# A change to a kernel

A Trainium2 kernel in raw Bass. Each change is traced through the code before it is run; then its result is given, and at the end why.

## The inputs

From the reference program:

~~~python
kernel_name = 'mk_flamingo_gated_d2_seqx_r4_70f2af'
~~~

The reference program's inputs, by name, type and shape:

~~~text
x: float32 [4, 512, 256]
ctx_1024: float32 [4, 64, 256]
mask_1x1xSxS2_ik0: int32 [1, 1, 512, 64]
g_xattn: float32 [2]
g_ffn: float32 [2]
L0_xattn_Wq: float32 [256, 256]
L0_xattn_Wk: float32 [256, 256]
L0_xattn_Wv: float32 [256, 256]
L0_xattn_Wo: float32 [256, 256]
L0_ffn_Wr: float32 [256, 8]
L0_ffn_br: float32 [8]
L0_ffn_W1: float32 [8, 256, 1024]
L0_ffn_b1: float32 [8, 1024]
L0_ffn_W2: float32 [8, 1024, 512]
L0_ffn_b2: float32 [8, 512]
L0_ffn_W3: float32 [8, 512, 256]
L0_ffn_b3: float32 [8, 256]
L1_xattn_Wq_w: float32 [256, 256]
L1_xattn_Wq_b: float32 [256]
L1_xattn_Wk_w: float32 [256, 256]
L1_xattn_Wk_b: float32 [256]
L1_xattn_Wv_w: float32 [256, 256]
L1_xattn_Wv_b: float32 [256]
L1_xattn_Wo_w: float32 [256, 256]
L1_xattn_Wo_b: float32 [256]
L1_ffn_gate_w: float32 [2, 256]
L1_ffn_w1: float32 [2, 256, 1024]
L1_ffn_b1: float32 [2, 1024]
L1_ffn_w2: float32 [2, 1024, 256]
L1_ffn_b2: float32 [2, 256]
L1_ffn_sw1: float32 [256, 1024]
L1_ffn_sb1: float32 [1024]
L1_ffn_sw2: float32 [1024, 256]
L1_ffn_sb2: float32 [256]
~~~

## The kernel

This version passes the check below. Parts that the changes do not touch are left out, as marked.

~~~python
import numpy as np
from contextlib import ExitStack
import concourse.bass as bass
from concourse import mybir
F32 = mybir.dt.float32
F32R = mybir.dt.float32r
BF16 = mybir.dt.bfloat16
I32 = mybir.dt.int32
ALU = mybir.AluOpType
ACT = mybir.ActivationFunctionType
AX = mybir.AxisListType
B, S, D = 4, 512, 256
# ... lines 13 to 15 left out
P = 128
# ... lines 17 to 23 left out
E1, FH = 2, 1024
M1, M2, MH = F1 // P, F2 // P, FH // P
SLOT = 256
HALVES = SLOT // P
SLOTS0 = T // SLOT + E0 - 1
SLOTS1 = T // SLOT + E1 - 1
# ... lines 30 to 35 left out
def f32(ap):
    return ap.bitcast(F32)
# ... lines 38 to 56 left out
        link(nc.vector.scalar_tensor_tensor(out=rstd, in0=tmp, scalar=1.5, in1=rstd, op0=ALU.add, op1=ALU.mult))
    return nc.vector.scalar_tensor_tensor(out=shift, in0=mv[:, :, 0], scalar=-1.0, in1=rstd, op0=ALU.mult, op1=ALU.mult)
def attention_phase(nc, k, L, io):
    soft = L == 1
    E = E1 if soft else E0
    ctx = ExitStack()
    with ctx:
        def sb(name, shape, dt=F32):
            return ctx.enter_context(nc.sbuf_tensor(f"{name}_{L}", shape, dt))
        def sem(name):
            return ctx.enter_context(nc.semaphore(f"{name}_{L}"))
        w_raw, ctx_raw = k["w_raw"], k["ctx_raw"]
# ... lines 69 to 128 left out
        def _(sp):
            if not soft:
                sp.dma_start(k["x"][:, 0:TB, :], io["x"][0]).then_inc(x_ld[0], 16)
                sp.dma_start(ctx_raw[:], io["ctx"]).then_inc(k["ctx_ld"], 16)
                sp.dma_start(w_raw[:], io["wa"][L]).then_inc(k["wa_ld"], 16)
                for b in range(1, B):
                    sp.dma_start(k["x"][:, b * TB:(b + 1) * TB, :], io["x"][b]).then_inc(x_ld[b], 16)
                sp.dma_start(k["g_raw"][:], io["g"]).then_inc(g_ld, 16)
                sp.dma_start(br[:], io["br"]).then_inc(c_ld, 16)
                sp.dma_start(rw[:], io["rw"][L]).then_inc(c_ld, 16)
                sp.wait_ge(z_ok, 1)
                sp.wait_ge(x_ld[B - 1], 32)
                nz = 0
                for scratch in ("xs0", "ys0", "xs1", "ys1"):
                    rows = k[scratch].shape[0]
                    for a in range(0, rows, 1024):
                        n = min(1024, rows - a)
                        sp.dma_start(k[scratch][a:a + n, :].rearrange("(p r) d -> p (r d)", p=P),
                                     k["zeros"][:, 0:n // P * D]).then_inc(z_st, 16)
                        nz += 16
                sp.wait_ge(z_st, nz)
            else:
                sp.wait_ge(vz0, 1)
                sp.dma_start(bo[0:1, :], io["bo"]).then_inc(c_ld, 16)
                for dst, src in ((bq, "bq"), (bk, "bk"), (bv, "bv"), (mask_i, "mask")):
                    sp.dma_start(dst[:], io[src]).then_inc(c_ld, 16)
                sp.dma_start(rw[:], io["rw"][L]).then_inc(c_ld, 16)
                sp.wait_ge(wl_ok, 4)
                for h in range(2):
                    sp.dma_start(k["staging"][:, h], io["fw"][0, E1, :, h * FH:(h + 1) * FH]).then_inc(k["fw_ld"][h], 16)
        @block.gpsimd
        def _(pool):
            if soft:
# ... lines 162 to 172 left out
                for n in range(NT + 1):
                    if n < NT:
                        pool.wait_ge(mx_ok, n + 1)
                        nc.gpsimd.tensor_tensor(sc[:, n % 3], sc[:, n % 3], top[:, n % 2, :, None].to_broadcast([P, HEADS, KEYS]),
                                                ALU.subtract).then_inc(sub_ok, 1)
                        if n % TB == 1 and n // TB + 3 < B:
                            gather(n // TB + 3)
                    if n:
                        pool.wait_ge(sum_ok, n)
                        nc.gpsimd.tensor_tensor(sc[:, (n - 1) % 3], sc[:, (n - 1) % 3],
                                                rden[:, (n - 1) % 2, :, None].to_broadcast([P, HEADS, KEYS]), ALU.mult).then_inc(nm_ok, 1)
# ... lines 184 to 201 left out
        def _(act):
            act.wait_ge(k["ctx_ld"], 16)
            nc.scalar.activation(ctx_hi[:], ctx_raw[:, :, :, None, :].to_broadcast([P, C, B, 2, KEYS]), ACT.Copy).then_inc(ctxh_ok, 1)
            act.wait_ge(k["wa_ld"], 16 * (L + 1))
            for w in range(4):
                nc.scalar.activation(w_hi[:, w], w_raw[:, w], ACT.Copy).then_inc(wh_ok, 1)
# ... lines 208 to 329 left out
        def _(dve):
            chain = [0]
            def link(ins):
                chain[0] += 1
                ins.then_inc(dve_chain, 1)
                dve.wait_ge(dve_chain, chain[0])
# ... lines 336 to 351 left out
            def input_lo(b, th, tl):
                dve.wait_ge(th, b + 1)
                nc.vector.tensor_tensor(k["xT_lo"][:, :, b * S:(b + 1) * S], ps[:, 0:2, :],
                                        f32(k["xT_hi"][:, :, b * S:(b + 1) * S]), ALU.subtract).then_inc(tl, 1)
            def q_lo(b):
                dve.wait_ge(qh_ok, b + 1)
                if soft:
                    for m in range(C):
                        last = nc.vector.scalar_tensor_tensor(out=qT_lo[:, b % 2, m], in0=ps[:, 2 + m, :], scalar=bq[:, m:m + 1],
                                                              in1=f32(qT_hi[:, b % 2, m]), op0=ALU.add, op1=ALU.subtract)
                else:
                    last = nc.vector.tensor_tensor(qT_lo[:, b % 2], ps[:, 2:4, :], f32(qT_hi[:, b % 2]), ALU.subtract)
                last.then_inc(ql_ok, 1)
            def output_parts(b, c):
# ... lines 366 to 369 left out
                nc.vector.tensor_tensor(oT_lo[:, c], ps[:, 6 + c, :], f32(oT_hi[:, c]), ALU.subtract).then_inc(ol_ok, 1)
# ... lines 371 to 385 left out
            def logits(b):
# ... lines 387 to 390 left out
                else:
                    last = nc.vector.tensor_tensor(k["lg0"][:, b * TB:(b + 1) * TB, :], lg, br[:, None, :].to_broadcast([P, TB, E]), ALU.add)
                last.then_inc(lg_ok, 1)
            def weights_lo(w):
                dve.wait_ge(wh_ok, w + 1)
                nc.vector.tensor_tensor(w_lo[:, w], w_raw[:, w], f32(w_hi[:, w]), ALU.subtract).then_inc(wl_ok, 1)
            def spread_lo(c):
                for h in range(HPC):
                    dve.wait_ge(kzh_ok, c * HPC + h + 1)
                    nc.vector.scalar_tensor_tensor(out=kz_lo[:, :, c, h * KEYS:(h + 1) * KEYS],
                                                   in0=kT[:, c, :].rearrange("p (b n) -> p b n", b=B), scalar=k["head_rows"][:, h:h + 1],
                                                   in1=f32(kz_hi[:, :, c, h * KEYS:(h + 1) * KEYS]),
                                                   op0=ALU.mult, op1=ALU.subtract).then_inc(kzl_ok, 1)
            dve.wait_ge(ctxh_ok, 1)
            nc.vector.tensor_tensor(ctx_lo[:].rearrange("p c b t n -> p (c b) t n"),
                                    ctx_raw[:].rearrange("p c b n -> p (c b) n")[:, :, None, :].to_broadcast([P, C * B, 2, KEYS]),
                                    f32(ctx_hi[:].rearrange("p c b t n -> p (c b) t n")), ALU.subtract).then_inc(ctxl_ok, 1)
# ... lines 408 to 428 left out
            if soft:
# ... lines 430 to 432 left out
                nc.vector.tensor_tensor(rw_lo[:], rw[:], f32(rw_hi[:]), ALU.subtract).then_inc(rw_ok, 1)
                nc.vector.tensor_tensor(bo_lo[:], bo[:], f32(bo_hi[:]), ALU.subtract).then_inc(rw_ok, 1)
                nc.vector.tensor_copy(ones_r[:].rearrange("p (a n) -> p a n", a=2), cap[:, 0:1, :].to_broadcast([P, 2, KEYS])).then_inc(rw_ok, 1)
# ... lines 436 to 462 left out
            else:
                for n in range(TICKS):
                    b, r = divmod(n, TB)
                    if n < NT:
# ... lines 467 to 469 left out
                        nc.vector.scalar_tensor_tensor(out=sc[:, n % 3], in0=ps[:, 6:8, :].rearrange("p c (h n) -> p (c h) n", h=HPC), scalar=MASKED,
                                                       in1=cap[:, r, None, :].to_broadcast([P, HEADS, KEYS]),
# ... lines 472 to 495 left out
                    if r == 3:
                        if b + 2 < B:
                            input_lo(b + 2, th1_ok, tl1_ok)
                        if 0 <= b - 1 < B:
                            dve.wait_ge(oh_ok, b)
                            nc.vector.tensor_tensor(oT_lo[:], ps[:, 2:4, :], f32(oT_hi[:]), ALU.subtract).then_inc(ol_ok, 1)
# ... lines 502 to 690 left out
                        if b >= 2:
                            pe.wait_ge(y_used, b - 1)
                        if b >= 3:
                            pe.wait_ge(lg_ok, b - 2)
                        input_T(b + 2)
                    if r == 3 and 0 <= b - 2 < B:
                        pe.wait_ge(tl1_ok, min(b + 3, B))
                        pe.wait_ge(y_used, b - 1)
                        if b >= 3:
                            pe.wait_ge(lg_ok, b - 2)
                        rows_T(b - 2)
class Routing:
    def __init__(self, pool, act, dve, pe, meta_ok, pos_ok):
        self.pool, self.act, self.dve, self.pe = pool, act, dve, pe
        self.meta_ok, self.pos_ok = meta_ok, pos_ok
def routing_steps(nc, k, L, sb, sem):
    E = E1 if L else E0
    lg, pos, meta, xs = (k[f"{n}{L}"] for n in ("lg", "pos", "meta", "xs"))
    top = sb("top", [P, NT])
    eq = sb("eq", [P, NT, E])
    rank = sb("rank", [P, E])
    oh = sb("oh", [P, NT, E])
    oh_b = sb("oh_b", [P, NT, E], BF16)
    tot = sb("tot", [P, E, NT])
    inside = sb("inside", [P, E, NT])
    upto = sb("upto", [P, E, NT])
    step = sb("step", [P, T // SLOT])
    over = sb("over", [P, E, T // SLOT])
    slots = sb("slots", [P, E])
    some = sb("some", [P, E])
    ends = sb("ends", [P, E + 1])
    seen = sb("seen", [P, E + 1])
    ones = sb("ones", [P, E])
    word = sb("word", [P, E])
    place = sb("place", [P, NT, E])
    posf = sb("posf", [P, NT])
    chain_s, consts, oh_ok, pre_ok, pos_ok, scat, meta_ok = (
        sem(n) for n in ("r_chain", "consts", "oh_ok", "pre_ok", "pos_ok", "scat", "meta_ok"))
# ... lines 729 to 735 stand in the diff
            nc.gpsimd.memset(step[:, j:j + 1], float(j * SLOT)).then_inc(consts, 1)
        nc.gpsimd.memset(ones[:], 1.0).then_inc(consts, 1)
        nc.gpsimd.memset(ends[:, 0:1], 0.0).then_inc(consts, 1)
        nc.gpsimd.memset(seen[:, 0:1], 0.0).then_inc(consts, 1)
        nc.gpsimd.memset(meta[:], 0).then_inc(consts, 1)
# ... lines 741 to 746 stand in the diff
                                    in_=k["xn"][:, t, :], in_offset=None).then_inc(scat, 16)
        pool.wait_ge(scat, 16 * NT)
    def on_act(act):
        if L:
            act.wait_ge(exp_step, 1)
            nc.scalar.activation(eq[:], eq[:], ACT.Exp).then_inc(exp_step, 1)
    def on_dve(dve, between=lambda step: None):
        chain = [0]
        def link(ins):
            chain[0] += 1
            ins.then_inc(chain_s, 1)
            dve.wait_ge(chain_s, chain[0])
        def first_best(src):
            link(nc.vector.tensor_reduce(top[:], src, AX.X, ALU.max))
            link(nc.vector.tensor_tensor(eq[:], src, top[:, :, None].to_broadcast([P, NT, E]), ALU.is_ge))
            link(nc.vector.tensor_tensor(eq[:], eq[:], rank[:, None, :].to_broadcast([P, NT, E]), ALU.mult))
            link(nc.vector.tensor_reduce(top[:], eq[:], AX.X, ALU.max))
            link(nc.vector.tensor_tensor(oh[:], eq[:], top[:, :, None].to_broadcast([P, NT, E]), ALU.is_ge))
        dve.wait_ge(consts, E + T // SLOT + 6)
        if L:
            link(nc.vector.tensor_reduce(top[:], lg[:], AX.X, ALU.max))
            nc.vector.tensor_tensor(eq[:], lg[:], top[:, :, None].to_broadcast([P, NT, E]), ALU.subtract).then_inc(exp_step, 1)
            dve.wait_ge(exp_step, 2)
            link(nc.vector.tensor_copy(lg[:], eq[:]))
        first_best(lg[:])
        nc.vector.tensor_copy(oh_b[:], oh[:]).then_inc(oh_ok, 1)
        between(0)
        dve.wait_ge(pre_ok, 1)
        link(nc.vector.tensor_copy(tot[:], ps[:, 1, 0:NT * E].rearrange("p (t e) -> p e t", e=E)))
        link(nc.vector.tensor_tensor_scan(upto[:].rearrange("p e t -> p (e t)"), inside[:].rearrange("p e t -> p (e t)"),
                                          tot[:].rearrange("p e t -> p (e t)"), 0.0, ALU.mult, ALU.add))
        link(nc.vector.tensor_tensor(over[:], upto[:, :, NT - 1:NT].to_broadcast([P, E, T // SLOT]),
                                     step[:, None, :].to_broadcast([P, E, T // SLOT]), ALU.is_gt))
        link(nc.vector.tensor_reduce(slots[:], over[:], AX.X, ALU.add))
        link(nc.vector.tensor_scalar(some[:], slots[:], 0.0, None, ALU.is_gt))
        link(nc.vector.tensor_tensor_scan(ends[:, 1:E + 1], ones[:], slots[:], 0.0, ALU.mult, ALU.add))
        link(nc.vector.tensor_tensor_scan(seen[:, 1:E + 1], ones[:], some[:], 0.0, ALU.mult, ALU.add))
        link(nc.vector.scalar_tensor_tensor(out=word[:], in0=ends[:, 1:E + 1], scalar=float(1 << BITS), in1=ends[:, 0:E],
                                            op0=ALU.mult, op1=ALU.add))
        link(nc.vector.scalar_tensor_tensor(out=word[:], in0=seen[:, 0:E], scalar=float(1 << 2 * BITS), in1=word[:],
                                            op0=ALU.mult, op1=ALU.add))
# ... lines 788 to 790 left out
        link(nc.vector.tensor_tensor(tot[:], upto[:], tot[:], ALU.subtract))
        link(nc.vector.tensor_scalar(slots[:], ends[:, 0:E], float(SLOT), float(0 if L else SLOT), ALU.mult, ALU.add))
        link(nc.vector.tensor_tensor(tot[:], tot[:], slots[:, :, None].to_broadcast([P, E, NT]), ALU.add))
# ... lines 794 to 797 left out
        nc.vector.tensor_copy(pos[:], posf[:]).then_inc(pos_ok, 1)
# ... lines 799 to 803 left out
    return Routing(on_pool, on_act, on_dve, on_pe, meta_ok, pos_ok)
def slots_of(nc, eng, meta, e, most):
    word = eng.value_load(meta[0:1, bass.ds(e, 1)], min_val=0, max_val=(((E0 << BITS) + most) << BITS) + most)
    why = "the table is built with these bounds"
    n0 = nc.s_assert_within(eng.snap(word & ((1 << BITS) - 1)), 0, most - 1, skip_runtime_bounds_check_because=why)
    n1 = nc.s_assert_within(eng.snap((word >> BITS) & ((1 << BITS) - 1)), 0, most, skip_runtime_bounds_check_because=why)
    v = nc.s_assert_within(eng.snap(word >> 2 * BITS), 0, E0, skip_runtime_bounds_check_because=why)
    return n0, n1, v
def experts_phase(nc, k, io):
    BL = M1 + M2
    ctx = ExitStack()
    with ctx:
        def sb(name, shape, dt=F32):
            return ctx.enter_context(nc.sbuf_tensor(f"e_{name}", shape, dt))
        def sem(name):
            return ctx.enter_context(nc.semaphore(f"e_{name}"))
        w1_raw, w2_raw, w3_raw = sb("w1_raw", [P, M1, C, P]), sb("w2_raw", [P, M2, M1, P]), sb("w3_raw", [P, M2, D])
        w1_hi, w2_hi, w3_hi = sb("w1_hi", [P, M1, C, P], F32R), sb("w2_hi", [P, M2, M1, P], F32R), sb("w3_hi", [P, M2, D], F32R)
        w1_lo, w2_lo, w3_lo = sb("w1_lo", [P, M1, C, P], F32R), sb("w2_lo", [P, M2, M1, P], F32R), sb("w3_lo", [P, M2, D], F32R)
        W1Q = 4
        Q1 = M1 // W1Q
        W2_AT = (3, 6, M1, M1 + 1)
        W3_AT = M1 + 2
        w2_ld = [sem(f"w2_ld{h}") for h in range(2)]
        b12, b3e = sb("b12", [P, E0 * BL]), sb("b3e", [P, D])
        b3_ld, zero_ok = sem("b3_ld"), sem("zero_ok")
        warm = sb("warm", [P, 2])
        be = sb("be", [P, BL])
        be_ok = sem("be_ok")
        xg = sb("xg", [P, HALVES, D])
        gT_hi, gT_lo = sb("gT_hi", [P, C, SLOT], F32R), sb("gT_lo", [P, C, SLOT], F32R)
        h32 = sb("h32", [P, 2, SLOT])
        h_hi, h_lo = sb("h_hi", [P, BL, SLOT], F32R), sb("h_lo", [P, BL, SLOT], F32R)
        yo = sb("yo", [P, HALVES, D])
        b_ld, w1_ld, w3_ld, xg_ld, y_st = (sem(n) for n in ("b_ld", "w1_ld", "w3_ld", "xg_ld", "y_st"))
        w1h_ok, w1l_ok, w2h_ok, w2l_ok, w3h_ok, w3l_ok = (sem(n) for n in ("w1h_ok", "w1l_ok", "w2h_ok", "w2l_ok", "w3h_ok", "w3l_ok"))
        gt_done, gh_ok, gl_ok, hb_done = (sem(n) for n in ("gt_done", "gh_ok", "gl_ok", "hb_done"))
        gelu_ok, hh_ok, hl_ok, y_done, y_used = (sem(n) for n in ("gelu_ok", "hh_ok", "hl_ok", "y_done", "y_used"))
        ps, meta, xs, ys = k["ps"], k["meta0"], k["xs0"], k["ys0"]
        route = routing_steps(nc, k, 0, sb, sem)
        block = ctx.enter_context(nc.Block())
# ... lines 845 to 851 stand in the diff
                with sp.If(n0 < n1):
                    sp.wait_ge(w1l_ok, v * W1Q + 1)
                    sp.dma_start(w1_raw[:], io["W1"][bass.ds(e * P, P)]).then_inc(w1_ld, 16)
                    for h in range(2):
                        sp.wait_ge(w2l_ok, v * M2 + (h + 1) * M2 // 2)
                        cols = slice(h * M2 // 2, (h + 1) * M2 // 2)
                        sp.dma_start(w2_raw[:, cols], io["W2"][bass.ds(e * P, P), cols]).then_inc(w2_ld[h], 16)
# ... lines 859 to 864 stand in the diff
                return scratch[bass.ds((s + 1) * SLOT, SLOT), :].rearrange("(t p) d -> p t d", p=P)
            def slot(s, e=None):
                pool.wait_ge(gt_done, s + 1)
                pool.dma_start(xg[:], rows_of(xs, s + 1)).then_inc(xg_ld, 16)
                pool.wait_ge(y_used, HALVES * s + HALVES)
# ... lines 870 to 879 stand in the diff
            pool.wait_ge(route.meta_ok, 2)
            with pool.Fori(0, E0) as e:
                n0, n1, v = slots_of(nc, pool, meta, e, SLOTS0)
                with pool.If(n0 < n1):
                    slot(n0, e)
                    with pool.If(n0 + 1 < n1):
                        with pool.Fori(n0 + 1, n1) as s:
                            slot(s)
                    pool.end_ifs()
                pool.end_ifs()
            pool.wait_ge(y_used, HALVES * n1 + HALVES)
            pool.dma_start(rows_of(ys, n1 - 1), yo[:]).then_inc(y_st, 16)
            pool.wait_ge(y_st, n1 * 16 + 32)
        @block.scalar
        def _(act):
            def slot(s, v=None):
                for m in range(BL):
                    act.wait_ge(hb_done, s * BL + m + 2)
                    act.wait_ge(hl_ok, s * BL + m + 1)
                    nc.scalar.activation(h32[:, m % 2], ps[:, 2 + m % 2, 0:SLOT], ACT.Gelu, bias=be[:, m:m + 1]).then_inc(gelu_ok, 1)
                    if v is not None and m in W2_AT:
                        i = W2_AT.index(m)
                        if i % 2 == 0:
                            act.wait_ge(w2_ld[i // 2], 16 * v + 16)
                        nc.scalar.activation(w2_hi[:, i], w2_raw[:, i], ACT.Copy).then_inc(w2h_ok, 1)
                    if v is not None and m == W3_AT:
                        act.wait_ge(w3_ld, 16 * v + 16)
                        act.wait_ge(y_done, (s + 1) * HALVES + 1)
                        nc.scalar.activation(w3_hi[:], w3_raw[:], ACT.Copy).then_inc(w3h_ok, 1)
                    if m == M1 - 1:
                        transposed(s + 1)
            def transposed(s):
                act.wait_ge(gt_done, s + 1)
                nc.scalar.activation(gT_hi[:], ps[:, 0, :].rearrange("p (c n) -> p c n", c=C), ACT.Copy).then_inc(gh_ok, 1)
            act.sem_inc(gelu_ok, 2)
            act.wait_ge(zero_ok, 1)
            act.wait_ge(route.meta_ok, 2)
            with act.Fori(0, E0) as e:
                n0, n1, v = slots_of(nc, act, meta, e, SLOTS0)
                with act.If(n0 < n1):
                    nc.scalar.activation(warm[:, 1:2], warm[:, 0:1], ACT.Gelu)
# ... lines 921 to 936 left out
        def _(dve):
            def transposed(s):
                dve.wait_ge(gh_ok, s + 1)
                nc.vector.tensor_tensor(gT_lo[:], ps[:, 0, :].rearrange("p (c n) -> p c n", c=C), f32(gT_hi[:]),
                                        ALU.subtract).then_inc(gl_ok, 1)
            def finish(s, loads):
                dve.wait_ge(b3_ld, 16 * loads)
                dve.wait_ge(y_st, 16 * s + 16)
                for t in range(HALVES):
                    dve.wait_ge(y_done, HALVES * s + t + 2)
                    nc.vector.tensor_tensor(yo[:, t], ps[:, 4 + t, 0:D], b3e[:], ALU.add).then_inc(y_used, 1)
            def slot(s, v, first):
                for m in range(BL):
# ... lines 950 to 953 left out
                    nc.vector.tensor_tensor(h_lo[:, m], h32[:, m % 2], f32(h_hi[:, m]), ALU.subtract).then_inc(hl_ok, 1)
                    if m == 1:
                        finish(s, v + 1 if first else v + 2)
                    if first and m in W2_AT:
                        i = W2_AT.index(m)
                        dve.wait_ge(w2h_ok, v * M2 + i + 1)
                        nc.vector.tensor_tensor(w2_lo[:, i], w2_raw[:, i], f32(w2_hi[:, i]), ALU.subtract).then_inc(w2l_ok, 1)
                    if first and m == W3_AT:
                        dve.wait_ge(w3h_ok, v + 1)
                        nc.vector.tensor_tensor(w3_lo[:], w3_raw[:], f32(w3_hi[:]), ALU.subtract).then_inc(w3l_ok, 1)
# ... lines 964 to 967 left out
            route.dve(dve)
            dve.wait_ge(b_ld, 16)
            with dve.Fori(0, E0) as e:
                n0, n1, v = slots_of(nc, dve, meta, e, SLOTS0)
                with dve.If(n0 < n1):
                    dve.wait_ge(gelu_ok, n0 * BL + 2)
                    nc.vector.tensor_copy(be[:], b12[:, bass.ds(e * BL, BL)]).then_inc(be_ok, 1)
                    for h in range(W1Q):
                        dve.wait_ge(w1h_ok, W1Q * v + h + 1)
                        w = slice(h * Q1, (h + 1) * Q1)
                        nc.vector.tensor_tensor(w1_lo[:, w], w1_raw[:, w], f32(w1_hi[:, w]), ALU.subtract).then_inc(w1l_ok, 1)
# ... lines 979 to 990 left out
        def _(pe):
            def transpose_slot(s):
                pe.wait_ge(xg_ld, 16 * s + 16)
                for c in range(C):
                    for t in range(HALVES):
                        last = nc.tensor.transpose(ps[:, 0, c * SLOT + t * P:c * SLOT + (t + 1) * P],
                                                   xg[:, t, c * P:(c + 1) * P], k["ident"][:])
                last.then_inc(gt_done, 1)
# ... lines 999 to 1029 left out
            route.pe(pe)
            pe.wait_ge(route.pos_ok, 1)
            transpose_slot(0)
            pe.wait_ge(route.meta_ok, 2)
# ... lines 1034 to 1042 left out
def last_ffn_phase(nc, k, io, out):
    FF = E1 + 1
    UNITS = T // SLOT
    PB = UNITS // B
    ctx = ExitStack()
    with ctx:
        def sb(name, shape, dt=F32):
            return ctx.enter_context(nc.sbuf_tensor(f"f_{name}", shape, dt))
        def sem(name):
            return ctx.enter_context(nc.semaphore(f"f_{name}"))
        CH = FH
        tick, tick_ok = sb("tick", [P, 2]), sem("tick_ok")
# ... lines 1055 to 1058 left out
        yo = xn[:, 14 * D:16 * D].rearrange("p (t d) -> p t d", t=HALVES)
        w1_hi, w1_lo = sb("w1_hi", [P, FF, C, FH], F32R), sb("w1_lo", [P, FF, C, FH], F32R)
        w2_hi, w2_lo = sb("w2_hi", [P, FF, MH, D], F32R), sb("w2_lo", [P, FF, MH, D], F32R)
        b1, b2 = sb("b1", [P, FF * MH]), sb("b2", [P, FF, D])
        rb = sb("rb", [P, E1 * MH])
        rb_hi, rb_lo = sb("rb_hi", [P, MH, P], F32R), sb("rb_lo", [P, MH, P], F32R)
        row = k["ctx_raw"][:].rearrange("p c b n -> p (c b n)").rearrange("p (e d) -> p e d", e=E1)
        gT_hi, gT_lo = sb("gT_hi", [P, C, SLOT], F32R), sb("gT_lo", [P, C, SLOT], F32R)
        h32 = sb("h32", [P, 2, SLOT])
        h_hi, h_lo = sb("h_hi", [P, MH, SLOT], F32R), sb("h_lo", [P, MH, SLOT], F32R)
        chain_s = sem("chain")
        b_ld, wh_ok, wl_ok, xg_ld, y_st, got, x_ok, o_st = (
            sem(n) for n in ("b_ld", "wh_ok", "wl_ok", "xg_ld", "y_st", "got", "x_ok", "o_st"))
        w_ld = k["fw_ld"]
        rb_ok, row_done = sem("rb_ok"), sem("row_done")
        gt_done, gh_ok, gl_ok, hb_done = (sem(n) for n in ("gt_done", "gh_ok", "gl_ok", "hb_done"))
        relu_ok, hh_ok, hl_ok, y_done, y_used = (sem(n) for n in ("relu_ok", "hh_ok", "hl_ok", "y_done", "y_used"))
        ps, meta, xs, ys = k["ps"], k["meta1"], k["xs1"], k["ys1"]
        HALF = [(f, which, h) for f, which in ((2, 0), (2, 1), (0, 1), (1, 1), (0, 0), (1, 0)) for h in range(2)]
        EARLY = 4
        route = routing_steps(nc, k, 1, sb, sem)
        block = ctx.enter_context(nc.Block())
        def parts(n):
            f, which, h = HALF[n]
            s = slice(h * CH, (h + 1) * CH)
            if which == 0:
                return [w[:, f].rearrange("p c n -> p (c n)")[:, s] for w in (w1_hi, w1_lo)]
            return [w[:, f].rearrange("p m n -> p (m n)")[:, s] for w in (w2_hi, w2_lo)]
        @block.sync
        def _(sp):
            for n, (f, which, h) in enumerate(HALF):
                if n >= 2:
                    sp.wait_ge(wl_ok, n - 1)
                    sp.dma_start(raw[n % 2], io["fw"][which, f, :, h * CH:(h + 1) * CH]).then_inc(w_ld[n % 2], 16)
                if n == 1:
                    sp.dma_start(b1[:], io["fb1"]).then_inc(b_ld, 16)
                    sp.dma_start(b2[:].rearrange("p f d -> p (f d)"), io["fb2"]).then_inc(b_ld, 16)
            for b in range(B):
                sp.wait_ge(x_ok, (b + 1) * TB)
                sp.dma_start(out[b], k["x"][:, b * TB:(b + 1) * TB, :]).then_inc(o_st, 16)
            sp.wait_ge(o_st, 16 * B)
        @block.gpsimd
        def _(pool):
            def slot(s):
                pool.wait_ge(gt_done, s + 1)
# ... lines 1104 to 1111 stand in the diff
            for e in range(E1):
                n0, n1, _ = slots_of(nc, pool, meta, e, SLOTS1)
                with pool.If(n0 < n1):
                    with pool.Fori(n0, n1) as s:
                        slot(s)
                pool.end_ifs()
            pool.wait_ge(y_st, n1 * 16 + 16)
            pool.wait_ge(gt_done, n1 + 1)
            nc.gpsimd.tensor_tensor(tick[:, 1:2], tick[:, 0:1], tick[:, 0:1], ALU.add).then_inc(tick_ok, 1)
            pool.wait_ge(tick_ok, 2)
            for t in range(NT):
                pool.indirect_dma_start(out=yg[:, t, :], out_offset=None, in_=ys,
                                        in_offset=bass.IndirectOffsetOnAxis(ap=k["pos1"][:, t:t + 1], axis=0)).then_inc(got, 16)
        @block.scalar
        def _(act):
            def weights_hi(n):
                act.wait_ge(w_ld[n % 2], 16 * (n // 2 + 1))
                nc.scalar.activation(parts(n)[0], raw[n % 2], ACT.Copy).then_inc(wh_ok, 1)
            def hidden(q, f, between=lambda m: None):
                for m in range(MH):
                    act.wait_ge(hb_done, q * MH + m + 1)
                    act.wait_ge(hl_ok, q * MH + m + 1)
                    nc.scalar.activation(h32[:, m % 2], ps[:, 2 + m % 2, 0:SLOT], ACT.Relu,
                                         bias=b1[:, f * MH + m:f * MH + m + 1]).then_inc(relu_ok, 1)
                    between(m)
            def transposed(s):
                act.wait_ge(gt_done, s + 1)
                nc.scalar.activation(gT_hi[:], ps[:, 0, :].rearrange("p (c n) -> p c n", c=C), ACT.Copy).then_inc(gh_ok, 1)
            act.sem_inc(relu_ok, 2)
            weights_hi(0)
            route.act(act)
            for n in range(1, EARLY):
                weights_hi(n)
            act.wait_ge(b_ld, 32)
            for u in range(PB):
                hidden(u, E1, lambda m: weights_hi(EARLY + u * MH // 2 + m // 2) if m % 2 else None)
            transposed(0)
            act.wait_ge(route.meta_ok, 2)
            for e in range(E1):
                n0, n1, _ = slots_of(nc, act, meta, e, SLOTS1)
                with act.If(n0 < n1):
                    with act.Fori(n0, n1) as s:
                        hidden(s + PB, e)
                        transposed(s + 1)
                act.end_ifs()
            with act.Fori(PB, UNITS) as u:
                hidden(u + n1, E1)
        @block.vector
        def _(dve):
            chain = [0]
            def link(ins):
                chain[0] += 1
                ins.then_inc(chain_s, 1)
                dve.wait_ge(chain_s, chain[0])
            def weights_lo(n):
                dve.wait_ge(wh_ok, n + 1)
                hi, lo = parts(n)
                nc.vector.tensor_tensor(lo, raw[n % 2], f32(hi), ALU.subtract).then_inc(wl_ok, 1)
            def transposed(s):
                dve.wait_ge(gh_ok, s + 1)
                nc.vector.tensor_tensor(gT_lo[:], ps[:, 0, :].rearrange("p (c n) -> p c n", c=C), f32(gT_hi[:]),
                                        ALU.subtract).then_inc(gl_ok, 1)
            def hidden(q, between=lambda m: None):
                for m in range(MH):
                    n = q * MH + m
                    dve.wait_ge(relu_ok, n + 3)
                    nc.vector.tensor_copy(h_hi[:, m], h32[:, m % 2]).then_inc(hh_ok, 1)
                    dve.wait_ge(hh_ok, n + 1)
                    nc.vector.tensor_tensor(h_lo[:, m], h32[:, m % 2], f32(h_hi[:, m]), ALU.subtract).then_inc(hl_ok, 1)
                    between(m)
            def add_shared(q, t, x_tile):
                dve.wait_ge(y_done, HALVES * q + t + 1)
                nc.vector.scalar_tensor_tensor(out=x_tile, in0=ps[:, 4 + t, 0:D], scalar=k["tg"][:, 3:4], in1=x_tile,
                                               op0=ALU.mult, op1=ALU.add).then_inc(y_used, 1)
            def add_routed(t):
                return nc.vector.scalar_tensor_tensor(out=k["x"][:, t, :], in0=yg[:, t, :], scalar=k["tg"][:, 3:4],
                                                      in1=k["x"][:, t, :], op0=ALU.mult, op1=ALU.add)
            dve.sem_inc(hl_ok, 2)
            dve.sem_inc(y_used, 2)
            route.dve(dve, lambda step: weights_lo(step))
            for n in range(2, EARLY):
                weights_lo(n)
            for u in range(PB):
                hidden(u, lambda m: weights_lo(EARLY + u * MH // 2 + m // 2) if m % 2 else None)
                for t in range(HALVES):
                    add_shared(u, t, k["x"][:, u * HALVES + t, :])
            dve.wait_ge(b_ld, 32)
            link(nc.vector.tensor_scalar(rb[:], b1[:, 0:E1 * MH], 0.0, None, ALU.max))
            for e in range(E1):
                if e:
                    dve.wait_ge(row_done, e)
                rb_w = rb[:, e * MH:(e + 1) * MH, None].to_broadcast([P, MH, P])
                link(nc.vector.tensor_copy(rb_hi[:], rb_w))
                nc.vector.tensor_tensor(rb_lo[:], rb_w, f32(rb_hi[:]), ALU.subtract).then_inc(rb_ok, 1)
                if e == 0:
                    transposed(0)
            link(nc.vector.tensor_tensor(row[:, 0], b2[:, 0], b2[:, 1], ALU.add))
            link(nc.vector.tensor_tensor(row[:, 0], row[:, 0], b2[:, E1], ALU.add))
            link(nc.vector.tensor_copy(row[:, 1], row[:, 0]))
            dve.wait_ge(row_done, E1)
            for e in range(E1):
                link(nc.vector.tensor_tensor(row[:, e], row[:, e], ps[:, 7 - e, 0:D], ALU.add))
            for e in range(E1):
                n0, n1, _ = slots_of(nc, dve, meta, e, SLOTS1)
                with dve.If(n0 < n1):
                    with dve.Fori(n0, n1) as s:
                        hidden(s + PB)
                        transposed(s + 1)
                        dve.wait_ge(y_st, 16 * s + 16)
                        for t in range(HALVES):
                            dve.wait_ge(y_done, HALVES * (s + PB) + t + 1)
                            nc.vector.tensor_tensor(yo[:, t], ps[:, 4 + t, 0:D], row[:, e], ALU.add).then_inc(y_used, 1)
                dve.end_ifs()
            with dve.Fori(PB, UNITS - PB) as u:
                hidden(u + n1)
                for t in range(HALVES):
                    xt = k["x"][:, bass.ds(u * HALVES + t, 1), :].rearrange("p t d -> p (t d)")
                    add_shared(u + n1, t, xt)
            tiles = (B - 1) * TB // PB
            dve.wait_ge(y_used, (UNITS - PB + n1) * HALVES + 2)
            dve.wait_ge(got, 16 * NT)
            for u in range(UNITS - PB, UNITS):
                first = (u - (UNITS - PB)) * tiles
                hidden(u + n1, lambda m: add_routed(first + m).then_inc(x_ok, 1) if m < tiles else None)
                for t in range(HALVES):
                    link(add_routed(u * HALVES + t))
                for t in range(HALVES):
                    add_shared(u + n1, t, k["x"][:, u * HALVES + t, :])
            dve.wait_ge(y_used, (UNITS + n1) * HALVES + 2)
            dve.sem_inc(x_ok, TB)
        @block.tensor
        def _(pe):
            def transpose_slot(s):
                pe.wait_ge(xg_ld, 16 * s + 16)
                for c in range(C):
                    for t in range(HALVES):
                        last = nc.tensor.transpose(ps[:, 0, c * SLOT + t * P:c * SLOT + (t + 1) * P],
                                                   xg[:, t, c * P:(c + 1) * P], k["ident"][:])
                last.then_inc(gt_done, 1)
            def unit(q, f, xh, xl, between=lambda: None, weights=None):
                if weights:
                    pe.wait_ge(wl_ok, weights[0])
                for m in range(MH):
                    pe.wait_ge(relu_ok, q * MH + m + 1)
                    w = slice(m * P, (m + 1) * P)
                    for c in range(C):
                        last = mm3(nc, ps[:, 2 + m % 2, 0:SLOT], w1_hi[:, f, c, w], w1_lo[:, f, c, w], xh(c), xl(c), c == 0, c == C - 1)
                    last.then_inc(hb_done, 1)
                between()
                if weights:
                    pe.wait_ge(wl_ok, weights[1])
                for t in range(HALVES):
                    pe.wait_ge(y_used, HALVES * q + t + 1)
                    r = slice(t * P, (t + 1) * P)
                    for j in range(MH):
                        if t == 0:
                            pe.wait_ge(hl_ok, q * MH + j + 3)
                        last = mm3(nc, ps[:, 4 + t, 0:D], h_hi[:, j, r], h_lo[:, j, r], w2_hi[:, f, j], w2_lo[:, f, j], j == 0, j == MH - 1)
                    last.then_inc(y_done, 1)
            def shared(q, u, weights=None):
                unit(q, E1, lambda c: k["xT_hi"][:, c, bass.ds(u * SLOT, SLOT)],
                     lambda c: k["xT_lo"][:, c, bass.ds(u * SLOT, SLOT)], weights=weights)
            route.pe(pe)
            for u in range(PB):
                shared(u, u, (2, EARLY))
            pe.wait_ge(route.pos_ok, 1)
            transpose_slot(0)
            for e in range(E1):
                pe.wait_ge(wl_ok, EARLY + 2 * (e + 1))
                pe.wait_ge(rb_ok, e + 1)
                for j in range(MH):
                    last = mm3(nc, ps[:, 6 + e, 0:D], rb_hi[:, j], rb_lo[:, j], w2_hi[:, e, j], w2_lo[:, e, j], j == 0, j == MH - 1)
                last.then_inc(row_done, 1)
            pe.wait_ge(wl_ok, len(HALF))
            pe.wait_ge(route.meta_ok, 2)
            for e in range(E1):
                n0, n1, _ = slots_of(nc, pe, meta, e, SLOTS1)
                with pe.If(n0 < n1):
                    with pe.Fori(n0, n1) as s:
                        pe.wait_ge(gl_ok, s + 1)
                        unit(s + PB, e, lambda c: gT_hi[:, c], lambda c: gT_lo[:, c], lambda: transpose_slot(s + 1))
                pe.end_ifs()
            with pe.Fori(PB, UNITS) as u:
                shared(u + n1, u)
def build(nc, io, out):
    ctx = ExitStack()
    with ctx:
        def sb(name, shape, dt=F32):
            return ctx.enter_context(nc.sbuf_tensor(name, shape, dt))
        k = {
            "ps": ctx.enter_context(nc.psum_tensor("psum", [P, 8, 512], F32)),
            "x": sb("x_res", [P, NT, D]),
            "xn": sb("x_norm", [P, NT, D]),
            "ident": sb("ident", [P, P]),
            "head_rows": sb("head_rows", [P, HPC]),
            "below": sb("below", [P, P], BF16),
            "ones_b": sb("ones_b", [P, P], BF16),
            "w_raw": sb("w_raw", [P, 4, C, D]), "ctx_raw": sb("ctx_raw", [P, C, B, KEYS]),
            "g_raw": sb("g_raw", [P, 4]), "tg": sb("tg", [P, 4]),
            "lg0": sb("lg0", [P, NT, E0]), "lg1": sb("lg1", [P, NT, E1]),
            "pos0": sb("pos0", [P, NT], I32), "pos1": sb("pos1", [P, NT], I32),
            "meta0": sb("meta0", [1, E0 + 1], I32), "meta1": sb("meta1", [1, E1 + 1], I32),
        }
        k["staging"] = k["w_raw"][:].rearrange("p w c d -> p (w c d)").rearrange("p (h n) -> p h n", h=2)
        k["wa_ld"], k["ctx_ld"] = (ctx.enter_context(nc.semaphore(n)) for n in ("wa_ld", "ctx_ld"))
        k["fw_ld"] = [ctx.enter_context(nc.semaphore(f"fw_ld{h}")) for h in range(2)]
        for L, most in ((0, SLOTS0), (1, SLOTS1)):
            for n in ("xs", "ys"):
                k[f"{n}{L}"] = nc.dram_tensor(f"{n}{L}", ((most + 2 - L) * SLOT, D), F32, kind="Internal").ap()
        for L in range(2):
            with ExitStack() as inner:
                def isb(name, shape, dt=F32):
                    return inner.enter_context(nc.sbuf_tensor(f"{name}_{L}", shape, dt))
                if not L:
                    k["zeros"] = isb("zeros", [P, 1024 // P * D])
                k["xT_hi"], k["xT_lo"] = isb("xT_hi", [P, C, T], F32R), isb("xT_lo", [P, C, T], F32R)
                attention_phase(nc, k, L, io)
                if L:
                    last_ffn_phase(nc, k, io, out)
            if not L:
                experts_phase(nc, k, io)
def kernel(**inputs):
# ... lines 1334 to 1348 left out
    arrays = {
# ... lines 1350 to 1362 left out
        "b12": columns(np.concatenate([a["L0_ffn_b1"], a["L0_ffn_b2"]], axis=1)), "b3": a["L0_ffn_b3"].reshape(1, E0 * D),
        "fw": np.stack([split_rows(np.stack(ffn1)).reshape(E1 + 1, P, 2048), split_rows(np.stack(ffn2)).reshape(E1 + 1, P, 2048)]),
        "fb1": columns(np.concatenate([a["L1_ffn_b1"].reshape(-1), a["L1_ffn_sb1"]])),
        "fb2": np.concatenate([a["L1_ffn_b2"].reshape(-1), a["L1_ffn_sb2"]]).reshape(1, (E1 + 1) * D),
# ... lines 1367 to 1371 left out
    io = dict(ap)
    io["x"] = ap["x"].rearrange(rows, b=B, p=P)
    io["wa"], io["rw"] = (ap["wa0"], ap["wa1"]), (ap["rw0"], ap["rw1"])
    for n in ("g", "br", "bv", "b3", "fb2"):
        io[n] = ap[n].to_broadcast([P, ap[n].shape[1]])
    build(nc, io, out.rearrange(rows, b=B, p=P))
    r = run_bass_kernel_spmd(nc, [{f"in_{n}": v for n, v in arrays.items()}], core_ids=[0])
    return r.results[0]["out_0"].reshape(B, S, D)
~~~

## The check

Each version is built for the chip and then run in the instruction-level simulator with its race detector on. The run must end, and the outputs must be finite and agree with the reference within bounds. A version can fail by a data race, a semaphore race, a deadlock, NaN or inf, wrong values, a read of memory that it has not written, or a refusal by the build. The simulator fills memory that was never written with NaN and refuses most reads of bytes that still belong to an earlier tile.

## Change 1, to the kernel above

~~~diff
--- before.py
+++ after.py
@@ -729,7 +729,7 @@
     if L:
         exp_step = sem("exp_step")
     ps = k["ps"]
-    def on_pool(pool):
+    def on_pool(pool, meanwhile):
         for e in range(E):
             nc.gpsimd.memset(rank[:, e:e + 1], float(E - e)).then_inc(consts, 1)
         for j in range(T // SLOT):
@@ -741,6 +741,7 @@
         nc.gpsimd.memset(inside[:], 1.0).then_inc(consts, 1)
         pool.wait_ge(consts, E + T // SLOT + 5)
         nc.gpsimd.memset(inside[:, :, 0:1], 0.0).then_inc(consts, 1)
+        meanwhile()
         pool.wait_ge(pos_ok, 1)
         for t in range(NT):
             pool.indirect_dma_start(out=xs, out_offset=bass.IndirectOffsetOnAxis(ap=pos[:, t:t + 1], axis=0),
@@ -845,7 +846,6 @@
         @block.sync
         def _(sp):
             sp.dma_start(b12[:], io["b12"]).then_inc(b_ld, 16)
-            sp.dma_start(k["w_raw"][:], io["wa"][1]).then_inc(k["wa_ld"], 16)
             sp.wait_ge(route.meta_ok, 2)
             with sp.Fori(0, E0) as e:
                 n0, n1, v = slots_of(nc, sp, meta, e, SLOTS0)
@@ -859,6 +859,7 @@
                     sp.wait_ge(w3l_ok, v + 1)
                     sp.dma_start(w3_raw[:], io["W3"][bass.ds(e * P, P)]).then_inc(w3_ld, 16)
                 sp.end_ifs()
+            sp.dma_start(k["w_raw"][:], io["wa"][1]).then_inc(k["wa_ld"], 16)
         @block.gpsimd
         def _(pool):
             def rows_of(scratch, s):
@@ -870,10 +871,11 @@
                 if e is not None:
                     pool.dma_start(b3e[:], io["b3"][:, bass.ds(e * D, D)]).then_inc(b3_ld, 16)
                 pool.dma_start(rows_of(ys, s - 1), yo[:]).then_inc(y_st, 16)
-            nc.gpsimd.memset(warm[:], 0.0).then_inc(zero_ok, 1)
-            nc.gpsimd.memset(yo[:], 0.0).then_inc(zero_ok, 1)
-            pool.dma_start(b3e[:], io["b3"][:, 0:D]).then_inc(b3_ld, 16)
-            route.pool(pool)
+            def prepare():
+                nc.gpsimd.memset(warm[:], 0.0).then_inc(zero_ok, 1)
+                nc.gpsimd.memset(yo[:], 0.0).then_inc(zero_ok, 1)
+                pool.dma_start(b3e[:], io["b3"][:, 0:D]).then_inc(b3_ld, 16)
+            route.pool(pool, prepare)
             pool.dma_start(xg[:], xs[SLOT:2 * SLOT, :].rearrange("(t p) d -> p t d", p=P)).then_inc(xg_ld, 16)
             pool.wait_ge(zero_ok, 2)
             pool.dma_start(ys[0:SLOT, :].rearrange("(t p) d -> p t d", p=P), yo[:]).then_inc(y_st, 16)
@@ -1104,8 +1106,7 @@
                 pool.dma_start(xg, xs[bass.ds((s + 1) * SLOT, SLOT), :].rearrange("(t p) d -> p t d", p=P)).then_inc(xg_ld, 16)
                 pool.wait_ge(y_used, HALVES * (s + PB) + HALVES + 2)
                 pool.dma_start(ys[bass.ds(s * SLOT, SLOT), :].rearrange("(t p) d -> p t d", p=P), yo).then_inc(y_st, 16)
-            nc.gpsimd.memset(tick[:], 0.0).then_inc(tick_ok, 1)
-            route.pool(pool)
+            route.pool(pool, lambda: nc.gpsimd.memset(tick[:], 0.0).then_inc(tick_ok, 1))
             pool.dma_start(ys[SLOTS1 * SLOT:(SLOTS1 + 1) * SLOT, :].rearrange("(t p) d -> p t d", p=P), yg[:, 0:HALVES, :]).then_inc(y_st, 16)
             pool.dma_start(xg, xs[0:SLOT, :].rearrange("(t p) d -> p t d", p=P)).then_inc(xg_ld, 16)
             pool.wait_ge(route.meta_ok, 2)
~~~

### Trace

1. The diff, hunk by hunk.
 - Hunk 1: `on_pool` takes a callback `meanwhile`.
 - Hunk 2: `meanwhile()` runs after the second `inside` memset and before `pool.wait_ge(pos_ok, 1)`.
 - Hunk 3: the `w_raw` load (`wa_ld` +16) leaves the start of the experts phase's sync stream.
 - Hunk 4: the same load returns after the sync `Fori`.
 - Hunk 5: the memsets of `warm` and `yo` (`zero_ok`) and the first `b3e` load (`b3_ld`) move into `prepare`.
 - Hunk 6: the `tick` memset (`tick_ok`) moves into the callback of the L=1 routing.

2. Hunks 1 and 2, signature. Both callers pass a second argument, `route.pool(pool, prepare)` and `route.pool(pool, lambda: ...)`. `Routing` stores `on_pool` as `self.pool`, so no call lacks `meanwhile`. That closes on the printed calls.

3. `consts` count. The loops give E + T/SLOT. Then `ones`, `ends`, `seen`, `meta` and `inside` give 5, matching `pool.wait_ge(consts, E + T // SLOT + 5)`. The second `inside` memset makes +6, which is what DVE waits for. The callback increments only `zero_ok`, `b3_ld` or `tick_ok`, so no wait on `consts` changes its meaning.

4. Does the callback block a cycle? It contains no wait. Pool reaches `pos_ok` after three issued instructions in L=0 and one in L=1. DVE's way to `pos_ok` needs `consts` +6, issued before the callback. No cycle appears.

5. Hunks 3 and 4: `w_raw`. In L=0, `wa_ld` reaches 16; the moved load takes it to 32. The reader in attention L=1 has `act.wait_ge(k["wa_ld"], 16 * (L + 1))`, that is 32, before `w_hi`. DVE's `weights_lo` reads `w_raw` after `wh_ok`, which follows ACT. Can another DMA fill the count? Only two loads increment `wa_ld` in the printed lines, and the first was complete before L=0's weights were used.

6. Can the later load collide with `staging`, the same bytes? The L=1 sync stream issues the `staging` loads only after `sp.wait_ge(wl_ok, 4)`, and `wl_ok` follows `wh_ok`, which follows `wa_ld` ≥ 32. The late DMA has landed by then. Its source is an input, and the experts phase prints no other use of `w_raw`. The instruction sits after `sp.end_ifs()`, outside the loop, so it issues once whatever the experts' counts. Only time is lost.

7. Hunk 5, `yo`. Its first reader is the DMA into `ys[0:SLOT]`, after `pool.wait_ge(zero_ok, 2)`. Both memsets must be complete. DVE's `finish` writes `yo` after `y_st` ≥ 16*s + 16, hence for s=0 after that DMA. Order holds without the old place before routing.

8. `warm`. ACT has `act.wait_ge(zero_ok, 1)` before the `Gelu` on `warm[:, 0:1]`. The `warm` memset still precedes the `yo` memset on the same queue, so the first increment belongs to `warm` as before.

9. `b3e`. The first load gives `b3_ld` 16. The expert load in `slot(n0, e)` follows `pool.wait_ge(y_used, HALVES * s + HALVES)`: for s=0 that is 2, raised by `finish(0, 1)` on DVE after `dve.wait_ge(b3_ld, 16)`. So the second load cannot start until the first has landed and been read. The counts 16, 32 are unchanged.

10. Hunk 6, `tick`. The reader is `nc.gpsimd.tensor_tensor(tick[:, 1:2], tick[:, 0:1], tick[:, 0:1], ALU.add).then_inc(tick_ok, 1)`. Which wait orders the memset before it? `pool.wait_ge(tick_ok, 2)` stands after the read and covers only what follows. There is no wait for `tick_ok` ≥ 1 printed before it.

11. What ordered it before the change? The memset stood ahead of the `rank`, `step` and `inside` memsets on Pool, and Pool then waited for `consts` E + T/SLOT + 5. Each core serves its own partitions in sequence, so completion of those later memsets covers `tick`'s. Now the memset comes after that wait and after the last `consts` increment, so neither Pool's wait nor DVE's +6 covers it.

12. Do the later waits cover it? `pos_ok` comes from DVE and, of Pool's increments, depends on +6 only. `scat`, `xg_ld` and `y_st` come from DMAs that Pool issues after the memset, with no wait before them that covers it. `gt_done` comes from PE after `xg_ld`. `meta_ok` is raised on lines left out. No printed increment is attached to a Pool compute instruction issued after the memset until the add itself. So the only link is issue order on Pool, plus the generation of DMA descriptors there.

13. Is issue order enough? The Trainium skill's page on GPSIMD says completion gates only what waits on the semaphore, and that consecutive Pool instructions are no barrier between cores; its clear hazard is a read of another core's partitions. Here each core reads its own partitions, and microseconds of DMA lie between, so the value is almost surely 0.0 on the machine. The kernel itself waits on `consts` between two Pool memsets of `inside`, at the same partitions, and `pool.wait_ge(zero_ok, 2)` stands before a Pool DMA of `yo`. A detector that follows semaphores has no edge from the `tick` memset to the add. If it counts a DMA issued on Pool as following earlier Pool work, `scat` or `xg_ld` closes the gap; the printed lines do not settle that.

14. Remaining concerns: values. `tick[:, 1:2]` feeds nothing printed, so a stale read would not change outputs. Both `tick` columns are written by the full memset, so no NaN enters in program order. Buffer sizes do not change.

15. Weighing. The `w_raw`, `yo`, `warm` and `b3e` moves each keep a wait on their own semaphore. The `tick` move loses the `consts` wait that covered its memset, and the add reads those bytes with no replacement wait. The forecast is a data race on `tick` at the Pool add in the last phase, with a pass as the alternative if Pool order or the intervening DMAs are accepted as ordering.

Verdict before the run: it fails with a data race (chance of passing: 39 in 100).

### Result

The version failed with a data race.

~~~text
RaceCondition: Single-core race (core 0)
READ(f_tick) without proper synchronization with prior op WRITE(f_tick) which is Pool instruction #157, but this READ is only synchronized with Pool instructions through #156.
Prior Instruction I-4529 :  PL Memset out=[dt.float32@f_tick_set:[[2, 128], [1, 2]]] mode=Const constant=0  update:S[f_tick_ok]++1
Current Instruction I-4691 :  PL TensorTensor wait:S[f_gt_done]>=R[Pool_tmp_4688] out=[dt.float32@f_tick_set+1:[[2, 128], [1, 1]]] in=[dt.float32@f_tick_set:[[2, 128], [1, 1]], dt.float32@f_tick_set:[[2, 128], [1, 1]]] op=AluOpType.add  update:S[f_tick_ok]++1
  Fil
~~~

## Trying a fix

Step 10 found it: Pool memset #157 (I-4529) writes `f_tick`, but the add I-4691 is synchronized only through #156. Its printed wait on `f_gt_done` does not cover the memset. The add needs `tick_ok` at 1; the other moved writes keep waits before their uses.

~~~diff
--- before.py
+++ after.py
@@ -1119,4 +1119,5 @@
             pool.wait_ge(y_st, n1 * 16 + 16)
             pool.wait_ge(gt_done, n1 + 1)
+            pool.wait_ge(tick_ok, 1)
             nc.gpsimd.tensor_tensor(tick[:, 1:2], tick[:, 0:1], tick[:, 0:1], ALU.add).then_inc(tick_ok, 1)
             pool.wait_ge(tick_ok, 2)
~~~

Only the memset can supply `tick_ok` 1 before the add, so the new wait orders the write before the read. The add supplies the second increment after that wait, and `pool.wait_ge(tick_ok, 2)` keeps its meaning. No cycle or space is added. The remaining risk is a fault hidden by this one, for instance around the later `w_raw` load; its consumers wait for `wa_ld` 32, so a pass is expected. Chance of passing: 92 in 100.

The patched version passed the check.

The run confirms the forecast: the race on `tick` is gone and no second fault shows; the patched version was not run on a chip. The patch removes the reported race and keeps all six hunks. It gives up only the freedom of the add to start before the memset completes. Another place to mend would be inside the callback, with the wait right after the memset. The hunks passed together, so none is proven alone.

## Why change 1 failed

What protected the read before the change was the place of the `tick` memset ahead of `route.pool(pool)`: the later `consts` increments on Pool, and the waits on them, covered it. For E = 2 and T // SLOT = 8, Pool waits for 15 and DVE for 16, and after the change both counts can be reached before it completes. The rule that decides comes from the message: neither Pool issue order nor the DMAs issued in between give the checker an edge.

On a chip only the checker objects, likely: both operands start at the same partition, so each Q7 core reads what it wrote, and the Trainium skill's GPSIMD page puts the hazard between different cores. No printed line uses `tick[:, 1:2]`. Not run.

The trace in hindsight. Steps 10 to 12 decided it, and they hold: the read has no wait on `tick_ok` before it, and no `consts` increment comes after the memset any more.

Step 13 left open whether a DMA issued on Pool counts as following earlier Pool work; the message settles that it does not for the checker. Step 12 noted that `meta_ok` is raised on lines left out; the message shows that it gives no edge either. The patched version keeps every hunk of the change and passes, which agrees with steps 5 to 9 on `w_raw`, `yo`, `warm` and `b3e`.

To carry over. When a memset moves past the wait of a semaphore that later instructions on its queue incremented, list which waits before its first reader still cover it; where none does, give that reader a wait on the memset's own semaphore before the read. Neither Pool issue order nor DMAs issued in between count as that wait for the race detector.
